# A change to a kernel

A Trainium2 kernel in raw Bass. Each change is traced through the code before it is run; then its result is given, and at the end why.

## The inputs

The reference program's inputs, by name, type and shape:

~~~text
L0_attn_input_: float32 [4, 512, 256]
L0_attn_in_proj_w: float32 [2112, 256]
L0_attn_conv1d_weight: float32 [1536, 1, 4]
L0_attn_conv1d_bias: float32 [1536]
L0_attn_z_bias: float32 [512]
L0_attn_D: float32 [64]
L0_attn_out_proj_w: float32 [256, 512]
L0_ffn_Wg1: float32 [8, 256]
L0_ffn_Wg2: float32 [8, 8]
L0_ffn_Wup: float32 [8, 128, 256]
L0_ffn_bup: float32 [8, 128]
L0_ffn_Wdown: float32 [8, 256, 128]
L0_ffn_bdown: float32 [8, 256]
L0_c: float32 [4, 256]
L0_wmod: float32 [256, 1536]
~~~

## The kernel

This version passes the check below. Parts that the changes do not touch are left out, as marked.

~~~python
from contextlib import ExitStack
import concourse.bass as bass
from concourse import mybir
P = 128
BATCH, SEQ, DM = 4, 512, 256
DI, N_HEAD, HEAD, N_GRP, D_STATE = 512, 64, 8, 8, 64
KSIZE = 4
CHUNK = 64
N_EXP, D_EXP = 8, 128
TOK = BATCH * SEQ
N_TILE = TOK // P
TPB = SEQ // P
KD = DM // P
CT_ = DI // P
N_PROJ = 4 * CT_
N_CONV = 3 * CT_
N_IN = 4 * DI + N_HEAD
EPS = 1e-5
RANGE = 60.0
TINY = 1e-30
LEVELS = 8
F32 = mybir.dt.float32
BF16 = mybir.dt.bfloat16
I32 = mybir.dt.int32
ALU = mybir.AluOpType
ACT = mybir.ActivationFunctionType
AX = mybir.AxisListType
C_ID, C_ONE, C_TRI, C_RANK = 0, P, 2 * P, 2 * P + CHUNK
C_ALL = C_RANK + N_EXP * N_EXP
E_MID, E_AB, E_BH, E_AL = 0, P, 2 * P, 3 * P
E_ALL = 4 * P
def program_order():
    steps = [("mod",)]
    steps += [("ln1", b) for b in range(BATCH)]
    steps += [("dt", 0), ("dt", 1)]
    steps += [("softplus",), ("factors", 0), ("factors", 1), ("decays",), ("flag",)]
    steps += [("proj", 0, m) for m in range(N_PROJ)]
    for slot in range(BATCH + 1):
        steps.append(("gates", slot))
        proj = [("proj", slot + 1, m) for m in range(N_PROJ)] if slot + 1 < BATCH else []
        ffn = []
        if slot:
            b = slot - 1
            ffn = [("hid", b), ("gate1", b), ("gate2", b), ("score", b), ("spread", b)]
            ffn += [("up", b, e) for e in range(N_EXP)]
            ffn += [("down", b, i) for i in range(TPB)]
        rest = len(ffn)
        if slot < BATCH:
            for i in range(TPB):
                for n, kind in enumerate(("tr", "state", "y", "z", "out")):
                    steps.append((kind, slot, i))
                    if n < 3 and proj:
                        steps.append(proj.pop(0))
                    if ffn and n < 4:
                        steps.append(ffn.pop(0))
                    if kind == "out":
                        steps.append(("norm", slot, i))
        steps += ffn
        steps += proj
    return steps
def bank_jobs(step, tail):
    kind = step[0]
    ffn = [7, 2, 0, 1, 5, 6] if tail else [7, 2]
    if kind == "mod":
        return {"mod": 7}
    if kind == "ln1":
        return {("hT", step[1], k): (0, 1, 2, 3)[2 * (step[1] % 2) + k] for k in range(KD)}
    if kind == "dt":
        return {("dt", step[1]): 5 + step[1]}
    if kind == "factors":
        return {("E", step[1]): step[1]}
    if kind == "decays":
        return {("D", n): (2, 3, 4, 5)[n] for n in range(4)}
    if kind == "flag":
        return {"flag": 7}
    if kind == "proj":
        return {step: step[2] % 2}
    if kind == "gates":
        return {step: 7}
    if kind == "tr":
        return {("xt",) + step[1:]: 2, ("bt",) + step[1:]: 2,
                ("cb", 0) + step[1:]: 3, ("cb", 1) + step[1:]: 4}
    if kind == "state":
        jobs = {("st", 0) + step[1:]: 3, ("st", 1) + step[1:]: 4}
        if step[2] == TPB - 1:
            del jobs[("st", 1) + step[1:]]
        return jobs
    if kind == "y":
        return {("y", 0) + step[1:]: 5, ("y", 1) + step[1:]: 6}
    if kind == "z":
        return {step: 2}
    if kind == "out":
        return {step: 7}
    if kind == "hid":
        return {("hid", step[1], 0): 7, ("hid", step[1], 1): 2}
    if kind in ("gate1", "gate2"):
        return {step: 7}
    if kind == "spread":
        return {("sT", step[1]): 7, ("s3", step[1]): 2}
    if kind == "up":
        e = step[2]
        return {step: ffn[2 * e % len(ffn)], ("bc",) + step[1:]: ffn[(2 * e + 1) % len(ffn)]}
    if kind == "down":
        return {step: ffn[(3 + step[2]) % len(ffn)]}
    return {}
def adaln_block(nc, x_d, cT_d, wmod_d, win_d, cw_d, cb_d, zb_d, dh_d, wo_d, wg1_d, wg2_d,
                wup_d, bup_d, wdn_d, bdn_d, const_d, early_d, sel_d, gen_d, out_d):
    STEPS = program_order()
    tail_from = max(n for n, s in enumerate(STEPS) if s[0] in ("out", "norm"))
    bank_of, use_no, used = {}, {}, [0] * 8
    for n, step in enumerate(STEPS):
        for job, bank in bank_jobs(step, n > tail_from).items():
            bank_of[job], use_no[job] = bank, used[bank]
            used[bank] += 1
    bank2_before = {}
    n2 = 0
    for n, step in enumerate(STEPS):
        n2 += sum(1 for b in bank_jobs(step, n > tail_from).values() if b == 2)
        if step[0] == "y":
            bank2_before[step[1:]] = n2
    with ExitStack() as ctx:
        def sb(name, shape, dt=F32):
            return ctx.enter_context(nc.sbuf_tensor(name, shape, dt))
        def sem(name):
            return ctx.enter_context(nc.semaphore(name))
        ps = ctx.enter_context(nc.psum_tensor("ps", [P, 8, 512], F32))
        cst = sb("cst", [P, C_ALL])
        win = sb("win", [P, KD, N_IN])
        cw = sb("cw", [P, N_CONV, KSIZE])
        cb = sb("cb", [P, N_CONV])
        zb = sb("zb", [P, CT_])
        dh = sb("dh", [P, N_HEAD])
        wog = sb("wog", [P, CT_, DM])
        wg1 = sb("wg1", [P, KD, N_EXP])
        wg2 = sb("wg2", [N_EXP, N_EXP])
        wup = sb("wup", [P, KD, N_EXP * D_EXP])
        bup = sb("bup", [P, N_EXP])
        wdg = sb("wdg", [P, N_EXP, DM])
        bdg = sb("bdg", [N_EXP, DM])
        sel = sb("sel", [3 * N_EXP, N_EXP, P], BF16)
        identb = sb("identb", [P, P], BF16)
        half = sb("half", [P, 1])
        csb = sb("csb", [P, KD, BATCH])
        csil = sb("csil", [P, KD, BATCH])
        modT = sb("modT", [P, 6 * KD, BATCH])
        gates = sb("gates", [P, 2, DM])
        gsg = sb("gsg", [P, 2, KD, BATCH])
        hT = sb("hT", [P, KD, TOK])
        x1 = sb("x1", [P, 2, TPB, DM])
        conv = sb("conv", [P, 2, N_CONV, SEQ])
        sz = sb("sz", [P, CT_, SEQ])
        dt = sb("dt", [P, N_TILE, N_HEAD])
        fu = sb("fu", [P, N_TILE, N_HEAD])
        fv = sb("fv", [P, N_TILE, N_HEAD])
        fq = sb("fq", [P, N_TILE, N_HEAD])
        dec = sb("dec", [P, N_TILE, 2, N_HEAD // 2])
        flg = sb("flg", [P, 2])
        flsum = sb("flsum", [P, 1])
        flag = sb("flag", [1, 1], I32)
        xtok = sb("xtok", [P, 2, DI])
        xv = sb("xv", [P, 2, DI])
        btok = sb("btok", [P, 2, DI])
        gm = sb("gm", [P, 2, 2, 4 * CHUNK])
        ytok = sb("ytok", [P, 2, DI])
        yT = sb("yT", [P, 2, CT_, P])
        st = sb("st", [P, 4, 4 * CHUNK])
        scr = sb("scr", [P, 2, KD * P])
        xn = sb("xn", [P, 4, DM])
        bns = sb("bns", [P, 2, 6])
        mv = sb("mv", [P, 2, 2])
        rst = sb("rst", [P, 2, 1])
        hs = sb("hs", [P, N_EXP, SEQ])
        lg = sb("lg", [P, TPB, N_EXP])
        top = sb("top", [P, TPB, N_EXP])
        cmp_ = sb("cmp", [P, TPB, N_EXP, N_EXP])
        eq = sb("eq", [P, TPB, N_EXP, N_EXP])
        rank = sb("rank", [P, TPB, N_EXP])
        msum = sb("msum", [P, TPB])
        dl = sb("dl", [P, TPB, N_EXP])
        tl = sb("tl", [P, TPB, N_EXP])
        sc = sb("sc", [P, TPB, N_EXP])
        s3 = sb("s3", [P, TPB, 3, N_EXP], BF16)
        sT = sb("sT", [N_EXP, SEQ])
        th = sT
        s3T = sb("s3T", [3 * N_EXP, SEQ], BF16)
        g_tab = sb("g_tab", [P, 3, P])
        g_fac = sb("g_fac", [P, 2, N_HEAD])
        g_xs = sb("g_xs", [P, DI])
        g_st = sb("g_st", [P, 4 * CHUNK])
        g_dec = sb("g_dec", [P, N_HEAD // 2])
        lent = conv[:, 1].rearrange("p m t -> p (m t)")
        xin = lent[:, 0:N_TILE * DM].rearrange("p (i d) -> p i d", i=N_TILE)
        half_cols = (N_TILE // 2) * N_HEAD
        base = N_TILE * DM
        sp_t, sp_l = (lent[:, base + 1024 * k:base + 1024 * (k + 1)] for k in range(2))
        sp_w = xtok[:, :, :].rearrange("p a c -> p (a c)")
        sp_m = ytok[:, :, :].rearrange("p a c -> p (a c)")
        early = yT[:, 0].rearrange("p m t -> p (m t)")
        sel32 = xv[0:3 * N_EXP, :, :].rearrange("p a c -> p (a c)")
        wmod = hs[:, :, :].rearrange("p e t -> p (e t)")[:, 0:KD * 6 * DM].rearrange("p (k n) -> p k n", k=KD)
        dt_f = dt[:, :, :].rearrange("p i h -> p (i h)")
        fu_f = fu[:, :, :].rearrange("p i h -> p (i h)")
        fv_f = fv[:, :, :].rearrange("p i h -> p (i h)")
        fq_f = fq[:, :, :].rearrange("p i h -> p (i h)")
        ident = cst[:, C_ID:C_ID + P]
        ld_x = [sem(f"ld_x{b}") for b in range(BATCH)]
        names = ["cst", "c", "wmod", "win", "small", "wup", "ffn"]
        ld = {n: sem("ld_" + n) for n in names}
        ld_wo = sem("ld_wo")
        ld_wd = sem("ld_wd")
        ld_bd = sem("ld_bd")
        ld_res = [sem(f"ld_res{k}") for k in range(2)]
        full = [sem(f"bank{k}_full") for k in range(8)]
        consts_made = sem("consts_made")
        consts_cast = sem("consts_cast")
        csil_ready = sem("csil_ready")
        mod_ready = sem("mod_ready")
        diag_ready = sem("diag_ready")
        gates_ready = sem("gates_ready")
        pool_chain = sem("pool_chain")
        dve_chain = sem("dve_chain")
        act_chain = sem("act_chain")
        var_ready = sem("var_ready")
        rstd_ready = sem("rstd_ready")
        xn_ready = sem("xn_ready")
        xn_used = sem("xn_used")
        hT_ready = sem("hT_ready")
        abs_ready = sem("abs_ready")
        relu_ready = sem("relu_ready")
        expt_ready = sem("expt_ready")
        onep_ready = sem("onep_ready")
        ln_ready = sem("ln_ready")
        dt_ready = sem("dt_ready")
        q_ready = sem("q_ready")
        eclip_ready = sem("eclip_ready")
        uv_ready = sem("uv_ready")
        dec_ready = sem("dec_ready")
        clip_counted = sem("clip_counted")
        flag_ready = sem("flag_ready")
        tap0 = sem("tap0_written")
        taps = sem("taps_added")
        silu_done = sem("silu_done")
        xtok_ready = sem("xtok_ready")
        btok_ready = sem("btok_ready")
        gm_ready = sem("gm_ready")
        xv_ready = sem("xv_ready")
        xq_ready = sem("xq_ready")
        st_ready = sem("st_ready")
        yo_done = sem("yo_done")
        lg_ready = sem("lg_ready")
        ytok_ready = sem("ytok_ready")
        yT_ready = sem("yT_ready")
        x1_ready = sem("x1_ready")
        wog_ready = sem("wog_ready")
        wdg_ready = sem("wdg_ready")
        hid_ready = sem("hid_ready")
        th_ready = sem("th_ready")
        dl_ready = sem("dl_ready")
        tl_ready = sem("tl_ready")
        sc_ready = sem("sc_ready")
        sT_ready = sem("sT_ready")
        h_ready = sem("h_ready")
        hs_ready = sem("hs_ready")
        x2_ready = sem("x2_ready")
        g_table = sem("general_table_loaded")
        g_pe = sem("general_tensor_steps")
        g_act = sem("general_scalar_steps")
        g_dve = sem("general_vector_steps")
        stored = [sem(f"stored{k}") for k in range(2)]
        def bank(job):
            return ps[:, bank_of[job], :]
        def wait_bank(eng, job):
            eng.wait_ge(full[bank_of[job]], use_no[job] + 1)
        def done(eng, kind, tiles):
            if tiles > 0:
                where = divmod(tiles - 1, TPB)
                wait_bank(eng, (kind, 1) + where if kind == "y" else (kind,) + where)
        def tile_no(b, i):
            return b * TPB + i
        def chunks_before(b, i):
            return b * (2 * TPB - 1) + 2 * i
        def releases():
            when = {"mod": (mod_ready, 1), "flag": (flag_ready, 1)}
            for b in range(BATCH):
                for k in range(KD):
                    when["hT", b, k] = (hT_ready, KD * b + k + 1)
                    when["hid", b, k] = (hid_ready, KD * b + k + 1)
                for m in range(N_PROJ):
                    when["proj", b, m] = ((taps, 3 * (N_CONV * b + m + 1)) if m < N_CONV
                                          else (silu_done, N_PROJ * b + m + 1))
                when["gate1", b] = (th_ready, b + 1)
                when["gate2", b] = (lg_ready, b + 1)
                when["sT", b] = (sT_ready, 2 * b + 1)
                when["s3", b] = (sT_ready, 2 * b + 2)
                for e in range(N_EXP):
                    when["up", b, e] = (h_ready, N_EXP * b + e + 1)
                    when["bc", b, e] = (hs_ready, N_EXP * b + e + 1)
                for i in range(TPB):
                    n = tile_no(b, i)
                    when["xt", b, i] = (xtok_ready, n + 1)
                    when["bt", b, i] = (btok_ready, n + 1)
                    when["z", b, i] = (yT_ready, n + 1)
                    when["out", b, i] = (x1_ready, n + 1)
                    when["down", b, i] = (x2_ready, n + 1)
                    for a in range(2):
                        when["cb", a, b, i] = (gm_ready, 2 * n + a + 1)
                        when["st", a, b, i] = (st_ready, chunks_before(b, i) + a + 1)
                        when["y", a, b, i] = (ytok_ready, 2 * n + a + 1)
            for b in range(BATCH + 1):
                when["gates", b] = (gates_ready, b + 1)
            for h in range(2):
                when["dt", h] = (relu_ready, h + 1)
                when["E", h] = (clip_counted, h + 1)
            for n in range(4):
                when["D", n] = (dec_ready, 2 * n + 2)
            return when
        when_read = releases()
        before = {}
        for job in bank_of:
            for other in bank_of:
                if bank_of[other] == bank_of[job] and use_no[other] == use_no[job] - 1:
                    before[job] = other
        def wait_bank_free(pe, job):
            if job in before:
                pe.wait_ge(*when_read[before[job]])
        G_PRE = {"pe": 1, "act": 0, "dve": 2}
        G_LEVEL = {"pe": 5, "act": 1, "dve": 7}
        G_FIRST = {"pe": 2, "act": 3, "dve": 2}
        G_OTHER = {"pe": 4, "act": 3, "dve": 7}
        def g_before(engine, n):
            rows, i = divmod(n, TPB)
            tiles_first = rows + (1 if i else 0)
            return (n * (G_PRE[engine] + LEVELS * G_LEVEL[engine]) + tiles_first * G_FIRST[engine]
                    + (n - tiles_first) * G_OTHER[engine])
        g_bank = ps[:, 2, :]
        def general_pe(pe, b, i):
            n = tile_no(b, i)
            p0, a0, d0 = (g_before(e, n) for e in ("pe", "act", "dve"))
            tok = slice(i * P, (i + 1) * P)
            pe.wait_ge(btok_ready, n + 1)
            for j in range(CT_):
                ins = pe.transpose(g_bank[:, j * P:(j + 1) * P], conv[:, b % 2, j, tok], ident)
            ins.then_inc(g_pe, 1)
            p, a, d = p0 + G_PRE["pe"], a0 + G_PRE["act"], d0 + G_PRE["dve"]
            with pe.Fori(0, LEVELS) as lv:
                pe.wait_ge(g_dve, d + lv * G_LEVEL["dve"])
                pe.wait_ge(g_table, 16 * ((LEVELS + 1) * n + 1) + 16 * lv)
                for w in range(2):
                    ins = pe.matmul(g_bank[:, w * N_HEAD:(w + 1) * N_HEAD], g_tab[:, w, :], dt[:, n, :],
                                    start=True, stop=True)
                ins.then_inc(g_pe, 1)
                pe.wait_ge(g_act, a + 1 + lv * G_LEVEL["act"])
                for par in range(2):
                    if par:
                        pe.wait_ge(g_dve, d + 4 + lv * G_LEVEL["dve"])
                    rows = slice(64 * par, 64 * par + 64)
                    for j in range(CT_):
                        ins = pe.matmul(g_bank[:, j * P:(j + 1) * P], conv[rows, b % 2, CT_ + j, tok],
                                        conv[rows, b % 2, 2 * CT_ + j, tok], start=True, stop=True)
                    ins.then_inc(g_pe, 1)
                    pe.wait_ge(g_dve, d + 2 + 3 * par + lv * G_LEVEL["dve"])
                    for j in range(CT_):
                        g = 2 * j + par
                        ins = pe.matmul(g_bank[:, j * 64:(j + 1) * 64], g_gm(n)[:, j * P:(j + 1) * P],
                                        g_xs[:, g * 64:(g + 1) * 64], start=True, stop=True)
                    ins.then_inc(g_pe, 1)
            p, a, d = (p + LEVELS * G_LEVEL["pe"], a + LEVELS * G_LEVEL["act"], d + LEVELS * G_LEVEL["dve"])
            pe.wait_ge(g_dve, d)
            pe.wait_ge(g_table, 16 * (LEVELS + 1) * (n + 1))
            for w in range(3):
                ins = pe.matmul(g_bank[:, w * N_HEAD:(w + 1) * N_HEAD], g_tab[:, w, :], dt[:, n, :],
                                start=True, stop=True)
            ins.then_inc(g_pe, 1)
            pe.wait_ge(g_act, a + 3)
            pe.wait_ge(g_dve, d + 1)
            if i:
                for par in range(2):
                    if par:
                        pe.wait_ge(g_dve, d + 3)
                    rows = slice(64 * par, 64 * par + 64)
                    for j in range(CT_):
                        ins = pe.matmul(g_bank[:, j * 64:(j + 1) * 64], conv[rows, b % 2, 2 * CT_ + j, tok],
                                        g_st[rows, j * 64:(j + 1) * 64], start=True, stop=True)
                    ins.then_inc(g_pe, 1)
                pe.wait_ge(g_dve, d + 5)
            for g in range(N_GRP):
                j, par = g // 2, g % 2
                ins = pe.matmul(ps[64 * par:64 * par + 64, 2, j * 64:(j + 1) * 64],
                                btok[:, n % 2, g * 64:(g + 1) * 64], g_xs[:, g * 64:(g + 1) * 64],
                                start=True, stop=True)
            ins.then_inc(g_pe, 1)
            pe.wait_ge(g_dve, g_before("dve", n + 1))
        def general_act(act, b, i):
            n = tile_no(b, i)
            p0, a0, d0 = (g_before(e, n) for e in ("pe", "act", "dve"))
            p, d = p0 + G_PRE["pe"], d0 + G_PRE["dve"]
            with act.Fori(0, LEVELS) as lv:
                act.wait_ge(g_dve, d + lv * G_LEVEL["dve"])
                act.dma_start(g_tab[:, :, :], g_src[bass.ds(lv, 1)].rearrange("o p w c -> (o p) w c")
                              ).then_inc(g_table, 16)
                act.wait_ge(g_pe, p + 1 + lv * G_LEVEL["pe"])
                act.activation(g_fac[:, :, :].rearrange("p w h -> p (w h)"), g_bank[:, 0:2 * N_HEAD], ACT.Exp,
                               scale=-1.0).then_inc(g_act, 1)
            p, d = p + LEVELS * G_LEVEL["pe"], d + LEVELS * G_LEVEL["dve"]
            act.wait_ge(g_dve, d)
            act.dma_start(g_tab[:, :, :], g_src[LEVELS]).then_inc(g_table, 16)
            act.wait_ge(g_pe, p + 1)
            act.activation(g_fac[:, :, :].rearrange("p w h -> p (w h)"), g_bank[:, 0:2 * N_HEAD], ACT.Exp,
                           scale=-1.0).then_inc(g_act, 1)
            for par in range(2):
                rows = slice(64 * par, 64 * par + 64)
                src = ps[rows, 2, 2 * N_HEAD:3 * N_HEAD].rearrange("p (j a h) -> p a j h", a=2, h=8)[:, par]
                act.activation(g_dec[rows, :].rearrange("p (j h) -> p j h", h=8), src, ACT.Exp,
                               scale=-1.0).then_inc(g_act, 1)
            act.wait_ge(g_dve, g_before("dve", n + 1))
        def general_dve(dve, b, i):
            n = tile_no(b, i)
            p0, a0, d0 = (g_before(e, n) for e in ("pe", "act", "dve"))
            xraw = xv[:, n % 2, :]
            y = ytok[:, n % 2, :]
            def scaled(w):
                return g_fac[:, w, :, None].to_broadcast([P, N_HEAD, HEAD])
            def add_y(par, count):
                yv = y.rearrange("p (j a h d) -> p a j h d", a=2, h=8, d=HEAD)[:, par]
                u = g_fac[:, 1, :].rearrange("p (j a h) -> p a j h", a=2, h=8)[:, par]
                part = scr[:, 0, :].rearrange("p (j h d) -> p j h d", h=8, d=HEAD)
                dve.tensor_tensor(part, g_bank[:, 0:256].rearrange("p (j h d) -> p j h d", h=8, d=HEAD),
                                  u[:, :, :, None].to_broadcast([P, CT_, 8, HEAD]), ALU.mult).then_inc(g_dve, 1)
                dve.wait_ge(g_dve, count + 1)
                y3 = y.rearrange("p (j a c) -> p a j c", a=2, c=64)[:, par]
                dve.tensor_tensor(y3, y3, scr[:, 0, :].rearrange("p (j c) -> p j c", c=64),
                                  ALU.add).then_inc(g_dve, 1)
            dve.wait_ge(ytok_ready, 2 * n + 2)
            dve.wait_ge(g_pe, p0 + 1)
            dve.tensor_copy(xraw, g_bank).then_inc(g_dve, 1)
            dve.memset(y, 0.0).then_inc(g_dve, 1)
            p, a, d = p0 + G_PRE["pe"], a0 + G_PRE["act"], d0 + G_PRE["dve"]
            dve.wait_ge(g_dve, d)
            with dve.Fori(0, LEVELS) as lv:
                ld_, lp = lv * G_LEVEL["dve"], lv * G_LEVEL["pe"]
                dve.wait_ge(g_dve, d + ld_)
                dve.wait_ge(g_act, a + 1 + lv * G_LEVEL["act"])
                dve.tensor_tensor(g_xs[:, :].rearrange("p (h d) -> p h d", d=HEAD),
                                  xraw.rearrange("p (h d) -> p h d", d=HEAD), scaled(0),
                                  ALU.mult).then_inc(g_dve, 1)
                for par in range(2):
                    dve.wait_ge(g_pe, p + 2 + 2 * par + lp)
                    dve.tensor_tensor(g_gm(n).rearrange("p (j s) -> p j s", s=P),
                                      g_bank.rearrange("p (j s) -> p j s", s=P),
                                      g_tab[:, 2:3, :].to_broadcast([P, CT_, P]), ALU.mult).then_inc(g_dve, 1)
                    dve.wait_ge(g_pe, p + 3 + 2 * par + lp)
                    add_y(par, d + 2 + 3 * par + ld_)
            p, a, d = (p + LEVELS * G_LEVEL["pe"], a + LEVELS * G_LEVEL["act"], d + LEVELS * G_LEVEL["dve"])
            dve.wait_ge(g_act, a + 3)
            dve.wait_ge(g_dve, d)
            dve.tensor_tensor(g_xs[:, :].rearrange("p (h d) -> p h d", d=HEAD),
                              xraw.rearrange("p (h d) -> p h d", d=HEAD), scaled(0), ALU.mult).then_inc(g_dve, 1)
            if i:
                for par in range(2):
                    dve.wait_ge(g_pe, p + 2 + par)
                    add_y(par, d + 1 + 2 * par)
                dve.wait_ge(g_pe, p + 4)
                s3v = g_st[:, :].rearrange("p (h d) -> p h d", d=HEAD)
                dve.tensor_tensor(s3v, s3v, g_dec[:, :, None].to_broadcast([P, N_HEAD // 2, HEAD]),
                                  ALU.mult).then_inc(g_dve, 1)
                dve.wait_ge(g_dve, d + 6)
                dve.tensor_tensor(g_st[:, :], g_st[:, :], g_bank[:, 0:256], ALU.add).then_inc(g_dve, 1)
            else:
                dve.wait_ge(g_pe, p + 2)
                dve.tensor_copy(g_st[:, :], g_bank[:, 0:256]).then_inc(g_dve, 1)
            dve.wait_ge(g_dve, g_before("dve", n + 1))
        def g_gm(n):
            return gm[:, n % 2].rearrange("p a c -> p (a c)")
        g_src = gen_d.rearrange("l p (w c) -> l p w c", w=3)
        block = ctx.enter_context(nc.Block())
        @block.sync
        def _(sp):
            xr = x_d.rearrange("b (i p) d -> b p i d", p=P)
            outr = out_d.rearrange("b (i p) d -> b p i d", p=P)
            sp.dma_start(xin[:, 0:TPB, :], xr[0]).then_inc(ld_x[0], 16)
            sp.dma_start(cst[:, :], const_d).then_inc(ld["cst"], 16)
            sp.dma_start(early, early_d).then_inc(ld["cst"], 16)
            sp.dma_start(sel32, sel_d).then_inc(ld["cst"], 16)
            sp.dma_start(csb[:, :, :], cT_d.rearrange("(k p) b -> p k b", p=P)).then_inc(ld["c"], 16)
            for b in range(1, BATCH):
                sp.dma_start(xin[:, b * TPB:(b + 1) * TPB, :], xr[b]).then_inc(ld_x[b], 16)
            wmod_r = wmod_d.rearrange("(k p) n -> p k n", p=P)
            sp.dma_start(wmod, wmod_r).then_inc(ld["wmod"], 16)
            sp.dma_start(win[:, :, :], win_d.rearrange("(k p) n -> p k n", p=P)).then_inc(ld["win"], 16)
            for t, d in ((cw[:, :, :], cw_d), (cb[:, :], cb_d), (zb[:, :], zb_d), (dh[:, :], dh_d)):
                sp.dma_start(t, d).then_inc(ld["small"], 16)
            for t, d in ((wg1[:, :, :], wg1_d.rearrange("(k p) e -> p k e", p=P)), (wg2[:, :], wg2_d),
                         (bup[:, :], bup_d)):
                sp.dma_start(t, d).then_inc(ld["ffn"], 16)
            sp.dma_start(wup[:, :, :], wup_d.rearrange("(k p) n -> p k n", p=P)).then_inc(ld["wup"], 16)
            wo_r = wo_d.rearrange("(j p) n -> p j n", p=P)
            wd_r = wdn_d.rearrange("e p n -> p e n")
            for b in range(BATCH + 1):
                if b < BATCH:
                    if b >= 1:
                        done(sp, "out", TPB * b)
                    sp.dma_start(wog[:, :, :], wo_r).then_inc(ld_wo, 16)
                    if b >= 2:
                        sp.wait_ge(stored[b % 2], 16 * TPB * (b // 2))
                    sp.dma_start(x1[:, b % 2], xr[b]).then_inc(ld_res[b % 2], 16)
                    if b >= 1:
                        done(sp, "down", TPB * b)
                    sp.dma_start(wdg[:, :, :], wd_r).then_inc(ld_wd, 16)
                    sp.dma_start(bdg[:, :], bdn_d).then_inc(ld_bd, 16)
                if b >= 1:
                    for i in range(TPB):
                        sp.wait_ge(x2_ready, tile_no(b - 1, i) + 1)
                        sp.dma_start(outr[b - 1][:, i, :], x1[:, (b - 1) % 2, i, :]).then_inc(
                            stored[(b - 1) % 2], 16)
            for k in range(2):
                sp.wait_ge(stored[k], 16 * TPB * (BATCH // 2))
        @block.gpsimd
        def _(pool):
            chain = [0]
            def link(ins):
                chain[0] += 1
                ins.then_inc(pool_chain, 1)
                pool.wait_ge(pool_chain, chain[0])
            def rstd(n):
                pool.wait_ge(var_ready, n + 1)
                link(pool.tensor_scalar(rst[:, n % 2], mv[:, n % 2, 1:2], EPS, None, ALU.add))
                pool.tensor_tensor(rst[:, n % 2], rst[:, n % 2], half[:, 0:1], ALU.pow).then_inc(rstd_ready, 1)
            pool.memset(half[:, :], -0.5).then_inc(consts_made, 1)
            pool.wait_ge(consts_made, 1)
            for step in STEPS:
                kind = step[0]
                if kind == "ln1":
                    for i in range(TPB):
                        rstd(tile_no(step[1], i))
                elif kind == "tr":
                    b, i = step[1:]
                    n = tile_no(b, i)
                    if i == 0:
                        pool.wait_ge(gates_ready, b + 1)
                        pool.wait_ge(ld_wo, 16 * (b + 1))
                        pool.tensor_tensor(wog[:, :, :], wog[:, :, :],
                                           gates[:, 0:1, :].to_broadcast([P, CT_, DM]),
                                           ALU.mult).then_inc(wog_ready, 1)
                    r = n % 2
                    pool.wait_ge(uv_ready, 4)
# ... lines 546 to 552 left out
                    pool.tensor_tensor(xv[:, r].rearrange("p (h d) -> p h d", d=HEAD), xh,
                                       fv[:, n, :, None].to_broadcast([P, N_HEAD, HEAD]),
                                       ALU.mult).then_inc(xv_ready, 1)
                    pool.wait_ge(xv_ready, n + 1)
                    pool.tensor_tensor(xh, xh, fq[:, n, :, None].to_broadcast([P, N_HEAD, HEAD]),
                                       ALU.mult).then_inc(xq_ready, 1)
                elif kind == "norm":
# ... lines 560 to 571 left out
        def _(act):
            pending = []
            def silu_conv():
                if not pending:
                    return
                b, m = pending.pop()
                act.wait_ge(taps, 3 * (N_CONV * b + m + 1))
                dst = conv[:, b % 2, m, :]
                act.activation(dst, dst, ACT.Silu).then_inc(silu_done, 1)
            out_of_range = [None]
            act.wait_ge(ld["c"], 16)
            act.activation(csil[:, :, :], csb[:, :, :], ACT.Silu).then_inc(csil_ready, 1)
            for step in STEPS:
                kind = step[0]
# ... lines 586 to 615 left out
                elif kind == "decays":
                    for n in range(4):
# ... lines 618 to 620 left out
                        for par in range(2):
                            rows = slice(64 * par, 64 * par + 64)
                            src = ps[rows, bank_of[("D", n)], 0:cnt * N_HEAD].rearrange(
                                "p (i j a h) -> p i j a h", j=CT_, a=2, h=8)[:, :, :, par, :]
                            dst = dec[rows, 8 * h:8 * h + cnt, which, :].rearrange("p i (j h) -> p i j h", h=8)
                            ins = act.activation(dst, src, ACT.Exp, scale=-1.0)
                            ins.then_inc(dec_ready, 1)
                elif kind == "proj":
# ... lines 629 to 647 left out
                    else:
                        silu_conv()
                        if m == N_CONV:
                            act.wait_ge(yT_ready, TPB * b)
                        act.activation(sz[:, m - N_CONV, :], bank(step), ACT.Silu,
                                       bias=zb[:, m - N_CONV:m - N_CONV + 1]).then_inc(silu_done, 1)
                elif kind == "gates":
# ... lines 655 to 662 left out
                elif kind == "tr":
# ... lines 664 to 672 left out
                    if n >= 2:
                        done(act, "y", n - 1)
                    act.activation(btok[:, n % 2, :], bank(("bt", b, i)), ACT.Copy).then_inc(btok_ready, 1)
                elif kind == "y":
                    with act.If(out_of_range[0] > 0):
# ... lines 678 to 703 left out
                elif kind == "up":
                    b, e = step[1:]
                    wait_bank(act, step)
                    if b >= 1 and e == 0:
                        done(act, "down", TPB * b)
                    act.activation(hs[:, e, :], bank(step), ACT.Silu, bias=bup[:, e:e + 1]).then_inc(h_ready, 1)
        @block.vector
        def _(dve):
            chain = [0]
            def link(ins):
                chain[0] += 1
                ins.then_inc(dve_chain, 1)
                dve.wait_ge(dve_chain, chain[0])
            def stats(src, n):
                if n >= 2:
                    dve.wait_ge(xn_ready, n - 1)
                link(dve.bn_stats(bns[:, n % 2, :], src))
                dve.bn_aggr(mv[:, n % 2, :], bns[:, n % 2, :]).then_inc(var_ready, 1)
            def normalize(src, n):
                dve.wait_ge(rstd_ready, n + 1)
                dve.wait_ge(var_ready, n + 1)
                if n >= 4:
                    group, i = divmod(n - 4, TPB)
                    if i < TPB - 1:
                        dve.wait_ge(xn_used, (TPB - 1) * group + i + 1)
                    else:
                        wait_bank(dve, ("hT", group, 1) if group < BATCH else ("hid", group - BATCH, 1))
                dve.tensor_scalar(xn[:, n % 4, :], src, mv[:, n % 2, 0:1], rst[:, n % 2, 0:1],
                                  ALU.subtract, ALU.mult).then_inc(xn_ready, 1)
            out_of_range = [None]
# ... lines 734 to 737 left out
            for step in STEPS:
# ... lines 739 to 786 left out
                elif kind == "factors":
# ... lines 788 to 790 left out
                    dve.wait_ge(dt_ready, 2)
                    dve.tensor_scalar(sp_l[:, s], bank(("E", h)), -RANGE, RANGE, ALU.max,
                                      ALU.min).then_inc(eclip_ready, 1)
                    dve.wait_ge(eclip_ready, h + 1)
# ... lines 795 to 807 left out
                elif kind == "flag":
# ... lines 809 to 814 left out
                    for h in range(2):
                        s = slice(512 * h, 512 * h + 512)
                        fq_h = fq[:, 8 * h:8 * h + 8, :]
                        link(dve.reciprocal(fq_f[:, s], dt_f[:, s]))
                        dve.tensor_tensor(fq_h, fq_h, dh[:, None, :].to_broadcast([P, 8, N_HEAD]),
                                          ALU.mult).then_inc(q_ready, 1)
                elif kind == "proj":
# ... lines 822 to 959 left out
        def _(pe):
            def tile_cols(i):
                return slice(i * P, (i + 1) * P)
# ... lines 963 to 978 left out
            for step in STEPS:
# ... lines 980 to 990 left out
                elif kind == "dt":
# ... lines 992 to 995 left out
                    for i in range(8):
                        n = 8 * h + i
                        pe.wait_ge(hT_ready, KD * (n // TPB + 1))
                        for k in range(KD):
                            ins = pe.matmul(bank(job)[:, i * N_HEAD:(i + 1) * N_HEAD], hT[:, k, tile_cols(n)],
                                            win[:, k, 4 * DI:N_IN], start=(k == 0), stop=(k == KD - 1))
                    ins.then_inc(full[bank_of[job]], 1)
# ... lines 1003 to 1009 left out
                elif kind == "decays":
                    pe.wait_ge(dt_ready, 2)
                    for n in range(4):
# ... lines 1013 to 1018 left out
                        else:
                            pe.matmul(bank(job)[:, 0:cnt], early[:, E_BH:E_BH + P], dt_f[:, lo:lo + cnt],
                                      start=True, stop=False)
                            ins = pe.matmul(bank(job)[:, 0:cnt], early[:, E_AL:E_AL + P],
                                            dt_f[:, lo + N_HEAD:lo + N_HEAD + cnt], start=False, stop=True)
                        ins.then_inc(full[bank_of[job]], 1)
                elif kind == "flag":
# ... lines 1026 to 1051 left out
                elif kind == "tr":
                    b, i = step[1:]
                    pe.wait_ge(silu_done, N_PROJ * b + N_CONV)
                    for job, base in ((("xt", b, i), 0), (("bt", b, i), CT_)):
# ... lines 1056 to 1059 left out
                        if base == 0:
                            for par in range(2):
                                rows = slice(64 * par, 64 * par + 64)
                                job = ("cb", par, b, i)
                                wait_bank_free(pe, job)
                                for j in range(CT_):
                                    for c in range(2):
                                        t = slice(i * P + c * CHUNK, i * P + (c + 1) * CHUNK)
                                        ins = pe.matmul(
                                            ps[64 * c:64 * c + 64, bank_of[job], j * CHUNK:(j + 1) * CHUNK],
                                            conv[rows, b % 2, CT_ + j, t], conv[rows, b % 2, 2 * CT_ + j, t],
                                            start=True, stop=True)
                                ins.then_inc(full[bank_of[job]], 1)
                elif kind == "state":
                    b, i = step[1:]
                    n = tile_no(b, i)
                    pe.wait_ge(btok_ready, n + 1)
                    pe.wait_ge(xv_ready, n + 1)
                    for c in range(2):
                        job = ("st", c, b, i)
                        if job not in bank_of:
                            continue
                        rows = slice(64 * c, 64 * c + 64)
                        wait_bank_free(pe, job)
                        for g in range(N_GRP):
                            j, par = g // 2, g % 2
                            ins = pe.matmul(ps[64 * par:64 * par + 64, bank_of[job], j * CHUNK:(j + 1) * CHUNK],
                                            btok[rows, n % 2, g * 64:(g + 1) * 64],
                                            xv[rows, n % 2, g * 64:(g + 1) * 64], start=True, stop=True)
                        ins.then_inc(full[bank_of[job]], 1)
                elif kind == "y":
# ... lines 1091 to 1096 left out
                    for par in range(2):
                        rows = slice(64 * par, 64 * par + 64)
                        for c in range(2):
                            if i == 0 and c == 0:
# ... lines 1101 to 1103 left out
                            for j in range(CT_):
                                ins = pe.matmul(
                                    ps[64 * c:64 * c + 64, bank_of[("y", par, b, i)], j * CHUNK:(j + 1) * CHUNK],
                                    conv[rows, b % 2, 2 * CT_ + j, t], st[rows, k % 4, j * CHUNK:(j + 1) * CHUNK],
                                    start=(j == 0), stop=False, skip_group_check=True)
                    ins.then_inc(yo_done, 1)
                    pe.wait_ge(yo_done, n + 1)
                    for par in range(2):
                        job = ("y", par, b, i)
                        for c in range(2):
                            rows = slice(64 * c, 64 * c + 64)
                            for j in range(CT_):
                                g = 2 * j + par
                                last = pe.matmul(
                                    ps[rows, bank_of[job], j * CHUNK:(j + 1) * CHUNK],
                                    gm[rows, n % 2, par, j * CHUNK:(j + 1) * CHUNK],
                                    xv[rows, n % 2, g * 64:(g + 1) * 64],
                                    start=(i == 0 and c == 0 and j == 0), stop=True, skip_group_check=True)
                        if par == 0:
# ... lines 1123 to 1206 left out
def _shape_constants():
# ... lines 1208 to 1215 left out
    early[:, E_MID:E_MID + P] = same * (((tt >= mid) & (kk >= mid) & (kk <= tt)) * 1.0
                                    - ((tt < mid) & (kk < mid) & (kk > tt)) * 1.0)
    rows = np.arange(P)[:, None] * np.ones((1, P))
    early[:, E_AB:E_AB + P] = (rows >= mid) & (rows < CHUNK + mid)
    early[:, E_BH:E_BH + P] = rows >= CHUNK + mid
    early[:, E_AL:E_AL + P] = rows < mid
    c[:, C_TRI:C_TRI + CHUNK] = (k % CHUNK) <= np.arange(CHUNK)[None, :]
    s = np.zeros((P, N_EXP, P), np.float32)
# ... lines 1224 to 1248 left out
def kernel(**inputs):
    import numpy as np
    import concourse.bacc as bacc
    from concourse.bass_utils import run_bass_kernel_spmd
    a = {k: np.asarray(v) for k, v in inputs.items()}
    cont = np.ascontiguousarray
    def by_tile(v):
        return cont(np.moveaxis(v.reshape((-1, P) + v.shape[1:]), 0, 1))
    arrays = {
# ... lines 1258 to 1263 left out
        "b_z": by_tile(a["L0_attn_z_bias"]),
        "d_head": cont(np.broadcast_to(a["L0_attn_D"], (P, N_HEAD))),
        "w_out_T": cont(a["L0_attn_out_proj_w"].T),
        "w_g1_T": cont(a["L0_ffn_Wg1"].T),
# ... lines 1268 to 1278 left out
    args = [nc.dram_tensor(n, v.shape, mybir.dt.from_np(v.dtype), kind="ExternalInput").ap()
            for n, v in arrays.items()]
    args.append(nc.dram_tensor("out", (BATCH, SEQ, DM), F32, kind="ExternalOutput").ap())
    adaln_block(nc, *args)
# ... lines 1283 to 1285 left out
~~~

## The check

Each version is built for the chip and then run in the instruction-level simulator with its race detector on. The run must end, and the outputs must be finite and agree with the reference within bounds. A version can fail by a data race, a semaphore race, a deadlock, NaN or inf, wrong values, a read of memory that it has not written, or a refusal by the build. The simulator fills memory that was never written with NaN and refuses most reads of bytes that still belong to an earlier tile. The race detector takes semaphore waits and drains, with what follows from them, as order. Queue order serves between TensorE's matmuls and transposes, except in the row-tile case below; on another engine it does not order a compute instruction's write after an earlier compute instruction's read, whatever the distance. It also counts as data races, when nothing orders them, two engines on one PSUM bank and 32-partition quadrant, reads included; two matmuls from different row tiles of one tiling mode into one bank and quadrant; and two Pool instructions in which different Q7 cores both read or both write the same 16 partitions, the cores being counted from each operand's start partition. A wait on an engine's compute instruction covers its earlier compute instructions. Most reads of SBUF or PSUM bytes last written under another tensor's name are refused, padding included.

## Change 1, to the kernel above

~~~diff
--- before.py
+++ after.py
@@ -16,7 +16,7 @@
 N_CONV = 3 * CT_
 N_IN = 4 * DI + N_HEAD
 EPS = 1e-5
-RANGE = 60.0
+RANGE = 0.5
 TINY = 1e-30
 LEVELS = 8
 F32 = mybir.dt.float32
~~~

### Trace

**Step 1.** One hunk: `RANGE` goes from 60.0 to 0.5. The constant is the clip limit in `dve.tensor_scalar(sp_l[:, s], bank(("E", h)), -RANGE, RANGE, ALU.max, ALU.min)`. No shape, bank or count changes. The data reaching `fu`, `fv` and `flag` changes, and so may the branch `act.If(out_of_range[0] > 0)`.

**Step 2.** Does the clip alone spoil the result? Exponents from `E` are sums of dt over up to half a chunk of 64, so many should exceed 0.5. The fast path then gives wrong but finite values, since its factors come from exponents of at most 0.5. The flag should become positive and select `general_pe`, `general_act` and `general_dve`. The counting lines are left out. The verdict now concerns the general path.

**Step 3.** Do its counts agree? Tensor: one transpose increment; per level 1 + 2×2 = 5; last part 2 for i = 0, otherwise 1 + 2 + 1 = 4. Scalar: 0, 1, 3. Vector: 2; 1 + 2×3 = 7; then 2 or 1 + 4 + 2 = 7. These equal `G_PRE`, `G_LEVEL`, `G_FIRST`, `G_OTHER`. Tile 0 ends at PE 1+40+2 = 43, ACT 8+3 = 11, DVE 2+56+2 = 60, as `g_before(...,1)` says. Tile 5 starts with `tiles_first` = 2, tiles 0 and 4. Tile 15 starts with 4. All counts hold.

**Step 4.** Can `g_table` be met by a mix of DMAs? Tile 0, level 0 waits for 16, level 7 for 128, the last part for 144; tile 1 begins at 160. Each DMA is issued after `act.wait_ge(g_dve, d + lv * ...)`, which follows the PE's wait on the previous load. Only one is in flight, so the full 16 identifies it. The vector read of `g_tab[:, 2:3]` comes after a `g_pe` count that itself followed the table wait.

**Step 5.** Is bank 2 shared safely inside a level? PE writes the table product at p+1; ACT reads it; PE waits `g_act` before the parity-0 scores. DVE reads the scores at d+2, PE waits d+2 and writes the product, DVE reads it at d+3 and adds at d+4. Parity 1 uses rows 64:128, another row tile, but only after `pe.wait_ge(g_dve, d + 4 + ...)`. Level 7 ends at d+56, which the last part waits for. There a parity change waits d+3, and the state product waits d+5. No pair of row tiles is unordered.

**Step 6.** Are buffers reused too early? `add_y` rewrites `scr`; the old read was the add at d+4, whose completion PE waits for before the p+4 that DVE waits for. `g_xs` is rewritten after PE's p+5. `g_fac` is rewritten after DVE's previous level. `y` is cleared and `dve.wait_ge(g_dve, d)` precedes its read. The update of `g_st` in place waits d+6. The first `g_st` is a copy at i = 0, so no unwritten bytes are read.

**Step 7.** What about fast-path users? `dve.wait_ge(ytok_ready, 2 * n + 2)` puts the overwrite of `xv`, `gm` and `ytok` after the PE products. ACT stays until `g_before("dve", n + 1)`, so its later `btok` write is behind PE's general reads. Pool's refill of that `xv` slot should depend on a later `xtok_ready` from ACT; its wait lies in left-out lines. The `z` reader on PE is behind the closing wait.

**Step 8.** Is bank 2 free of `hid`, `s3` or `bc` when the general transpose starts? `general_pe` waits only for `btok_ready`. `bank2_before` is built for exactly the `y` steps, but its use is left out, so no fault can be stated.

**Step 9.** Are values right? Seven halvings of 128 plus the diagonal make 8 levels, with a ninth table for the state. One question stays: `fq` is D/dt, suggesting dt·x in `xtok`, while `xraw` is copied straight from transposed `conv` and no dt multiply is printed. The preparation of `xtok` and the use of `ytok` are left out, so this remains a doubt about values, not a demonstrated fault.

**Step 10.** Deadlock is unlikely: every wait inside a level points to an earlier phase, and Pool takes no part. The forecast is a pass through the general path. The riskiest access is the DVE overwrite of `xv` and `ytok`, closed by the `ytok_ready` wait. Wrong values from the dt scaling rank next.

Verdict before the run: it passes the check (chance of passing: 66 in 100).

### Result

The version failed with a data race.

~~~text
PsumBankConflict: PSUM bank conflict (core 0): PE WRITE(ps) and the earlier DVE READ(ps) both use PSUM bank 2, partitions 0-31, and nothing orders them: the earlier instruction is DVE instruction #581 and engine PE is only synchronized with DVE instructions through #575.
Prior Instruction I-2435 : DVE TensorTensor wait:S[h_ready]>=1 out=[dt.float32@hs_set:[[4096, 128], [1, 512]]] in=[dt.float32@hs_set:[[4096, 128], [1, 512]], dt.float32@ps_set+1024:[[4096, 128], [1, 512]]] op=AluOpType.mult  update:S[hs_ready]++1
Current Instruction I-5200 :  PE Matmult wait:S[btok_ready]>=6 out=[dt.float32@ps_set+1024:[[4096, 128], [1, 128]]] in=[dt.float32@cst_set:[[384, 128], [1, 128]], dt.float32@conv_set+6272:[[12288, 128], [1, 128]]] start_tensor_calc=True stop_tensor_calc=True is_transpose=True tile_size=(128, 128) tile_position=(0, 0) 
~~~

## Trying a fix

The prior access is DVE's `hs` multiply, waiting `h_ready` >= 1: job ("bc", 0, 0). The current one is `general_pe`'s first transpose, waiting `btok_ready` >= 6: n = 5, batch 1, tile 1. Both use `ps` offset 1024, bank 2.

`program_order` puts ("up", 0, 0) between ("state", 1, 1) and ("y", 1, 1), so that `bc` follows `bt` in the bank. `btok_ready` covers `bt`'s reader, not `bc`'s; `hs_ready` is not waited for. The smaller `RANGE` makes this branch run. Step 8 left it open.

PE must wait for the reader of the last bank-2 job before each `y`. `bank2_before[b, i] - 1` is that job's use number and `when_read` its release. The same wait mends tiles 2 and 3, after ("bc", 0, 4) and ("down", 0, 0), and later batches.

~~~diff
--- before.py
+++ after.py
@@ -339,4 +339,7 @@
             tok = slice(i * P, (i + 1) * P)
             pe.wait_ge(btok_ready, n + 1)
+            last2 = next(job for job in bank_of
+                         if bank_of[job] == 2 and use_no[job] == bank2_before[b, i] - 1)
+            pe.wait_ge(*when_read[last2])
             for j in range(CT_):
                 ins = pe.transpose(g_bank[:, j * P:(j + 1) * P], conv[:, b % 2, j, tok], ident)
~~~

The wait orders the transposes after the last bank-2 reader; earlier readers precede it through `wait_bank_free`. No count or space changes. A deadlock needs a reader placed after its engine's general part; the reported multiply had already run while `general_dve` still lacked the transposes, so that is unlikely. The larger risk is hidden behind the race: `fq` is D/dt, yet `xraw` gets no dt factor, so wrong values may follow. Chance of passing: 55 in 100.

The patched version passed the check.

The pass confirms that the added wait on the last bank-2 job orders the transposes after its reader, that no deadlock follows, and that the feared wrong values do not show, with `RANGE = 0.5` kept; the patched version was not run on a chip. It is a cure, giving up only the overlap of the transposes with that read. That earlier readers come first "through `wait_bank_free`" rests partly on left-out calls.

## Why change 1 failed

The rule is in the check and in the Trainium skill's PSUM page: TensorE writing while VectorE reads one bank and quadrant collides in hardware and mostly corrupts the read. The transpose could also overwrite data not yet read. A run on a chip could therefore give wrong values; none was made.

At `RANGE = 60.0` these lines stood unchanged. Likely the flag stayed zero and the branch was never entered.

The trace in hindsight. Step 8 asked the right question and then dropped it: "`bank2_before` is built for exactly the `y` steps, but its use is left out, so no fault can be stated." It left room for an unseen use to guard the transpose. `general_pe` is printed whole, and the only wait in it before its transposes is `pe.wait_ge(btok_ready, n + 1)`. Its call is left out, so a wait could have stood there; the message shows that none covers this reader. Listing the steps of slot 1 and looking up each release in `releases()` would have shown which reader that wait misses.

Step 5 treated bank 2 only within the general path, its levels and its last part, and what it says there holds. Step 10 forecast a pass, which was false, and named the `xv` and `ytok` overwrite as riskiest instead of this entry into the bank. The counts in Step 3 hold on recount.

The value doubt of Step 9 is not borne out: the patched version keeps `RANGE = 0.5`, changes no multiply and passes.

To carry over. Where a branch borrows a PSUM bank, list the last job of that bank before each entry in program order and check that the entry wait, or a wait that the engine has already passed, covers that job's reader, not merely an earlier job's.
